# Attention output projection moved to the query PSUM banks, and second-layer weight loads split and spread over later expert blocks

A Trainium2 kernel in raw Bass, reviewed for correctness before it was run.

## The reference

~~~python
import numpy as np
import jax
import jax.numpy as jnp
def _softmax(x, axis=-1):
    return jax.nn.softmax(x, axis=axis)
def _gelu(x):
    return jax.nn.gelu(x, approximate=True)
def _silu(x):
    return jax.nn.silu(x)
def _sigmoid(x):
    return jax.nn.sigmoid(x)
def _layernorm(x, axis=-1, eps=1e-05):
    m = jnp.mean(x, axis=axis, keepdims=True)
    v = jnp.var(x, axis=axis, keepdims=True)
    return (x - m) / jnp.sqrt(v + eps)
def _scatter_add(tgt, idx, src, axis=0):
    return tgt.at[idx].add(src)
def _segment_sum(src, seg, n):
    return jax.ops.segment_sum(src, seg, n)
kernel_name = 'mk_prb_d2_jaxref_r8_c2f5c0'
def setup_inputs(seed: int=0):
    np.random.seed(seed)
    _w = jnp.asarray
    def _L0_attn_setup():
        import jax, jax.numpy as jnp
        import numpy as np
        D_MODEL = 256
        NUM_HEADS = 16
        D_K = D_MODEL // NUM_HEADS
        def _heads(t, B, S):
            return t.reshape(B, S, NUM_HEADS, D_K).transpose(0, 2, 1, 3)
        key = jax.random.key(seed)
        ks = jax.random.split(key, 9)
        s = 1.0 / np.sqrt(D_MODEL)
        x = jax.random.normal(ks[0], (4, 512, D_MODEL), dtype=jnp.float32)
        wq = jax.random.uniform(ks[1], (D_MODEL, D_MODEL), jnp.float32, -s, s)
        bq = jax.random.uniform(ks[2], (D_MODEL,), jnp.float32, -s, s)
        wk = jax.random.uniform(ks[3], (D_MODEL, D_MODEL), jnp.float32, -s, s)
        bk = jax.random.uniform(ks[4], (D_MODEL,), jnp.float32, -s, s)
        wv = jax.random.uniform(ks[5], (D_MODEL, D_MODEL), jnp.float32, -s, s)
        bv = jax.random.uniform(ks[6], (D_MODEL,), jnp.float32, -s, s)
        wo = jax.random.uniform(ks[7], (D_MODEL, D_MODEL), jnp.float32, -s, s)
        bo = jax.random.uniform(ks[8], (D_MODEL,), jnp.float32, -s, s)
        return {'x': x, 'wq': wq, 'bq': bq, 'wk': wk, 'bk': bk, 'wv': wv, 'bv': bv, 'wo': wo, 'bo': bo}
    _L0_attn_in = _L0_attn_setup()
    def _L0_ffn_setup():
        import jax, jax.numpy as jnp
        import numpy as np
        E = 32
        D = 256
        I = 176
        NG = 8
        TKG = 4
        TOPK = 8
        SCALE = 2.5
        SI = I * 2
        def _route(x, router_weight, e_bias):
            T = x.shape[0]
            scores = jax.nn.sigmoid(x @ router_weight.T)
            sfc = scores + e_bias[None, :]
            grp = sfc.reshape(T, NG, E // NG)
            top2, _ = jax.lax.top_k(grp, 2)
            group_scores = top2.sum(-1)
            _, gidx = jax.lax.top_k(group_scores, TKG)
            gmask = jnp.zeros((T, NG), sfc.dtype).at[jnp.arange(T)[:, None], gidx].set(1.0)
            smask = jnp.repeat(gmask, E // NG, axis=1)
            masked = jnp.where(smask > 0, sfc, 0.0)
            _, topk_idx = jax.lax.top_k(masked, TOPK)
            topk_w = jnp.take_along_axis(scores, topk_idx, axis=1)
            topk_w = topk_w / (topk_w.sum(-1, keepdims=True) + 1e-20)
            topk_w = topk_w * SCALE
            combine = jnp.zeros((T, E), scores.dtype).at[jnp.arange(T)[:, None], topk_idx].add(topk_w)
            return combine
        key = jax.random.key(seed)
        ks = jax.random.split(key, 8)
        s = 0.02
        return {'hidden_states': jax.random.normal(ks[0], (2, 256, D), jnp.float32), 'router_weight': jax.random.normal(ks[1], (E, D), jnp.float32) * s, 'e_bias': jnp.zeros((E,), jnp.float32), 'Wg': jax.random.normal(ks[2], (E, I, D), jnp.float32) * s, 'Wu': jax.random.normal(ks[3], (E, I, D), jnp.float32) * s, 'Wd': jax.random.normal(ks[4], (E, D, I), jnp.float32) * s, 'sWg': jax.random.normal(ks[5], (SI, D), jnp.float32) * s, 'sWu': jax.random.normal(ks[6], (SI, D), jnp.float32) * s, 'sWd': jax.random.normal(ks[7], (D, SI), jnp.float32) * s}
    _L0_ffn_in = _L0_ffn_setup()
    def _L1_attn_setup():
        import jax, jax.numpy as jnp
        import numpy as np
        B, L, H, NH = (2, 256, 256, 16)
        K = H // NH
        EPS = 1e-05
        SCALE = K ** (-0.5)
        def _gla(q, k, v, g):
            def step(S, xs):
                q_t, k_t, v_t, g_t = xs
                S = jnp.exp(g_t)[:, :, None] * S + k_t[:, :, None] * v_t[:, None, :]
                o_t = jnp.einsum('bk,bkv->bv', q_t, S)
                return (S, o_t)
            S0 = jnp.zeros((q.shape[0], q.shape[2], v.shape[2]), dtype=q.dtype)
            xs = (jnp.swapaxes(q, 0, 1), jnp.swapaxes(k, 0, 1), jnp.swapaxes(v, 0, 1), jnp.swapaxes(g, 0, 1))
            _, o = jax.lax.scan(step, S0, xs)
            return jnp.swapaxes(o, 0, 1)
        key = jax.random.key(seed)
        k0, k1, k2, k3, k4 = jax.random.split(key, 5)
        std = 0.02
        return {'hidden_states': jax.random.normal(k0, (B, L, H), dtype=jnp.float32), 'Wq': jax.random.normal(k1, (K, H), dtype=jnp.float32) * std, 'Wk': jax.random.normal(k2, (K, H), dtype=jnp.float32) * std, 'Wog': jax.random.normal(k3, (H, H), dtype=jnp.float32) * std, 'Wig': jax.random.normal(k4, (H, H), dtype=jnp.float32) * std, 'g_weight': jnp.ones((H,), dtype=jnp.float32)}
    _L1_attn_in = _L1_attn_setup()
    def _L1_ffn_setup():
        import jax, jax.numpy as jnp
        import numpy as np
        N_EXPERTS = 8
        TOP_K = 2
        N_GROUP = 4
        TOPK_GROUP = 2
        ROUTED_SCALE = 1.0
        def _group_limited_topk(scores):
            T, N = scores.shape
            E = N // N_GROUP
            group_scores = scores.reshape(T, N_GROUP, E).max(axis=-1)
            _, gidx = jax.lax.top_k(group_scores, TOPK_GROUP)
            gmask = jax.nn.one_hot(gidx, N_GROUP, dtype=scores.dtype).sum(1)
            smask = jnp.repeat(gmask, E, axis=1)
            masked = jnp.where(smask > 0, scores, jnp.zeros((), scores.dtype))
            topk_w, topk_i = jax.lax.top_k(masked, TOP_K)
            return (topk_w, topk_i)
        key = jax.random.key(seed)
        ks = jax.random.split(key, 8)
        B, S, H, F, FS, N = (2, 128, 256, 176, 352, N_EXPERTS)
        std = jnp.float32(0.02)
        return {'hidden_states': jax.random.normal(ks[0], (B, S, H), jnp.float32), 'gate_weight': jax.random.normal(ks[1], (N, H), jnp.float32) * std, 'gate_w': jax.random.normal(ks[2], (N, F, H), jnp.float32) * std, 'up_w': jax.random.normal(ks[3], (N, F, H), jnp.float32) * std, 'down_w': jax.random.normal(ks[4], (N, H, F), jnp.float32) * std, 'sh_gate_w': jax.random.normal(ks[5], (FS, H), jnp.float32) * std, 'sh_up_w': jax.random.normal(ks[6], (FS, H), jnp.float32) * std, 'sh_down_w': jax.random.normal(ks[7], (H, FS), jnp.float32) * std}
    _L1_ffn_in = _L1_ffn_setup()
    _d = {'L0_attn_x': _L0_attn_in['x'], 'L0_attn_wq': _L0_attn_in['wq'], 'L0_attn_bq': _L0_attn_in['bq'], 'L0_attn_wk': _L0_attn_in['wk'], 'L0_attn_bk': _L0_attn_in['bk'], 'L0_attn_wv': _L0_attn_in['wv'], 'L0_attn_bv': _L0_attn_in['bv'], 'L0_attn_wo': _L0_attn_in['wo'], 'L0_attn_bo': _L0_attn_in['bo'], 'L0_ffn_router_weight': _L0_ffn_in['router_weight'], 'L0_ffn_e_bias': _L0_ffn_in['e_bias'], 'L0_ffn_Wg': _L0_ffn_in['Wg'], 'L0_ffn_Wu': _L0_ffn_in['Wu'], 'L0_ffn_Wd': _L0_ffn_in['Wd'], 'L0_ffn_sWg': _L0_ffn_in['sWg'], 'L0_ffn_sWu': _L0_ffn_in['sWu'], 'L0_ffn_sWd': _L0_ffn_in['sWd'], 'L1_attn_Wq': _L1_attn_in['Wq'], 'L1_attn_Wk': _L1_attn_in['Wk'], 'L1_attn_Wog': _L1_attn_in['Wog'], 'L1_attn_Wig': _L1_attn_in['Wig'], 'L1_attn_g_weight': _L1_attn_in['g_weight'], 'L1_ffn_gate_weight': _L1_ffn_in['gate_weight'], 'L1_ffn_gate_w': _L1_ffn_in['gate_w'], 'L1_ffn_up_w': _L1_ffn_in['up_w'], 'L1_ffn_down_w': _L1_ffn_in['down_w'], 'L1_ffn_sh_gate_w': _L1_ffn_in['sh_gate_w'], 'L1_ffn_sh_up_w': _L1_ffn_in['sh_up_w'], 'L1_ffn_sh_down_w': _L1_ffn_in['sh_down_w']}
    _x0 = _d['L0_attn_x']
    _d['L0_attn_x'] = jax.random.normal(jax.random.fold_in(jax.random.key(seed), 1), (4, 512, 256), dtype=_x0.dtype)
    del _x0
    return _d
def reference(L0_attn_x, L0_attn_wq, L0_attn_bq, L0_attn_wk, L0_attn_bk, L0_attn_wv, L0_attn_bv, L0_attn_wo, L0_attn_bo, L0_ffn_router_weight, L0_ffn_e_bias, L0_ffn_Wg, L0_ffn_Wu, L0_ffn_Wd, L0_ffn_sWg, L0_ffn_sWu, L0_ffn_sWd, L1_attn_Wq, L1_attn_Wk, L1_attn_Wog, L1_attn_Wig, L1_attn_g_weight, L1_ffn_gate_weight, L1_ffn_gate_w, L1_ffn_up_w, L1_ffn_down_w, L1_ffn_sh_gate_w, L1_ffn_sh_up_w, L1_ffn_sh_down_w):
    def _L0_attn_ref(x, wq, bq, wk, bk, wv, bv, wo, bo):
        import jax, jax.numpy as jnp
        import numpy as np
        D_MODEL = 256
        NUM_HEADS = 16
        D_K = D_MODEL // NUM_HEADS
        def _heads(t, B, S):
            return t.reshape(B, S, NUM_HEADS, D_K).transpose(0, 2, 1, 3)
        B, S, _ = x.shape
        Q = _heads(x @ wq.T + bq, B, S)
        K = _heads(x @ wk.T + bk, B, S)
        V = _heads(x @ wv.T + bv, B, S)
        Q = jax.nn.elu(Q) + 1.0
        K = jax.nn.elu(K) + 1.0
        KV = jnp.einsum('bhsd,bhse->bhde', K, V)
        QKV = jnp.einsum('bhsd,bhde->bhse', Q, KV)
        K_sum = jnp.sum(K, axis=-2)
        QK_sum = jnp.einsum('bhsd,bhd->bhs', Q, K_sum)
        out = QKV / (QK_sum[..., None] + 1e-08)
        out = out.transpose(0, 2, 1, 3).reshape(B, S, D_MODEL)
        return out @ wo.T + bo
    def _L0_ffn_ref(hidden_states, router_weight, e_bias, Wg, Wu, Wd, sWg, sWu, sWd):
        import jax, jax.numpy as jnp
        import numpy as np
        E = 32
        D = 256
        I = 176
        NG = 8
        TKG = 4
        TOPK = 8
        SCALE = 2.5
        SI = I * 2
        def _route(x, router_weight, e_bias):
            T = x.shape[0]
            scores = jax.nn.sigmoid(x @ router_weight.T)
            sfc = scores + e_bias[None, :]
            grp = sfc.reshape(T, NG, E // NG)
            top2, _ = jax.lax.top_k(grp, 2)
            group_scores = top2.sum(-1)
            _, gidx = jax.lax.top_k(group_scores, TKG)
            gmask = jnp.zeros((T, NG), sfc.dtype).at[jnp.arange(T)[:, None], gidx].set(1.0)
            smask = jnp.repeat(gmask, E // NG, axis=1)
            masked = jnp.where(smask > 0, sfc, 0.0)
            _, topk_idx = jax.lax.top_k(masked, TOPK)
            topk_w = jnp.take_along_axis(scores, topk_idx, axis=1)
            topk_w = topk_w / (topk_w.sum(-1, keepdims=True) + 1e-20)
            topk_w = topk_w * SCALE
            combine = jnp.zeros((T, E), scores.dtype).at[jnp.arange(T)[:, None], topk_idx].add(topk_w)
            return combine
        orig = hidden_states.shape
        x = hidden_states.reshape(-1, orig[-1])
        combine = _route(x, router_weight, e_bias)
        def body(acc, ws):
            wg, wu, wd, cw = ws
            h = jax.nn.silu(x @ wg.T) * (x @ wu.T)
            return (acc + cw[:, None] * (h @ wd.T), None)
        acc, _ = jax.lax.scan(body, jnp.zeros_like(x), (Wg, Wu, Wd, combine.T))
        shared = jax.nn.silu(x @ sWg.T) * (x @ sWu.T) @ sWd.T
        return (acc + shared).reshape(orig)
    def _L1_attn_ref(hidden_states, Wq, Wk, Wog, Wig, g_weight):
        import jax, jax.numpy as jnp
        import numpy as np
        B, L, H, NH = (2, 256, 256, 16)
        K = H // NH
        EPS = 1e-05
        SCALE = K ** (-0.5)
        def _gla(q, k, v, g):
            def step(S, xs):
                q_t, k_t, v_t, g_t = xs
                S = jnp.exp(g_t)[:, :, None] * S + k_t[:, :, None] * v_t[:, None, :]
                o_t = jnp.einsum('bk,bkv->bv', q_t, S)
                return (S, o_t)
            S0 = jnp.zeros((q.shape[0], q.shape[2], v.shape[2]), dtype=q.dtype)
            xs = (jnp.swapaxes(q, 0, 1), jnp.swapaxes(k, 0, 1), jnp.swapaxes(v, 0, 1), jnp.swapaxes(g, 0, 1))
            _, o = jax.lax.scan(step, S0, xs)
            return jnp.swapaxes(o, 0, 1)
        x = hidden_states
        q = x @ Wq.T
        k_sig = jax.nn.sigmoid(x @ Wk.T)
        q = jax.nn.silu(q) * SCALE
        gf = jax.nn.log_sigmoid(-k_sig)
        o = _gla(q, k_sig, x, gf)
        go = o @ Wog.T + x @ Wig.T
        rms = o * jax.lax.rsqrt(jnp.mean(o * o, axis=-1, keepdims=True) + EPS) * g_weight
        return rms * go * jax.nn.sigmoid(go)
    def _L1_ffn_ref(hidden_states, gate_weight, gate_w, up_w, down_w, sh_gate_w, sh_up_w, sh_down_w):
        import jax, jax.numpy as jnp
        import numpy as np
        N_EXPERTS = 8
        TOP_K = 2
        N_GROUP = 4
        TOPK_GROUP = 2
        ROUTED_SCALE = 1.0
        def _group_limited_topk(scores):
            T, N = scores.shape
            E = N // N_GROUP
            group_scores = scores.reshape(T, N_GROUP, E).max(axis=-1)
            _, gidx = jax.lax.top_k(group_scores, TOPK_GROUP)
            gmask = jax.nn.one_hot(gidx, N_GROUP, dtype=scores.dtype).sum(1)
            smask = jnp.repeat(gmask, E, axis=1)
            masked = jnp.where(smask > 0, scores, jnp.zeros((), scores.dtype))
            topk_w, topk_i = jax.lax.top_k(masked, TOP_K)
            return (topk_w, topk_i)
        B, S, H = hidden_states.shape
        h = hidden_states.reshape(-1, H)
        logits = h.astype(jnp.float32) @ gate_weight.astype(jnp.float32).T
        scores = jax.nn.softmax(logits, axis=-1)
        topk_w, topk_i = _group_limited_topk(scores)
        topk_w = (topk_w * ROUTED_SCALE).astype(h.dtype)
        wmat = (jax.nn.one_hot(topk_i, N_EXPERTS, dtype=topk_w.dtype) * topk_w[..., None]).sum(axis=1)
        g = jnp.einsum('th,nfh->ntf', h, gate_w)
        u = jnp.einsum('th,nfh->ntf', h, up_w)
        e = jnp.einsum('ntf,nhf->nth', jax.nn.silu(g) * u, down_w)
        routed = jnp.einsum('nth,tn->th', e, wmat)
        sg = h @ sh_gate_w.T
        su = h @ sh_up_w.T
        shared = jax.nn.silu(sg) * su @ sh_down_w.T
        return (routed + shared).reshape(B, S, H)
    x = L0_attn_x
    xn = _layernorm(x, axis=-1)
    x = x + _L0_attn_ref(xn, L0_attn_wq, L0_attn_bq, L0_attn_wk, L0_attn_bk, L0_attn_wv, L0_attn_bv, L0_attn_wo, L0_attn_bo) + _L0_ffn_ref(xn, L0_ffn_router_weight, L0_ffn_e_bias, L0_ffn_Wg, L0_ffn_Wu, L0_ffn_Wd, L0_ffn_sWg, L0_ffn_sWu, L0_ffn_sWd)
    xn = _layernorm(x, axis=-1)
    x = x + _L1_attn_ref(xn, L1_attn_Wq, L1_attn_Wk, L1_attn_Wog, L1_attn_Wig, L1_attn_g_weight) + _L1_ffn_ref(xn, L1_ffn_gate_weight, L1_ffn_gate_w, L1_ffn_up_w, L1_ffn_down_w, L1_ffn_sh_gate_w, L1_ffn_sh_up_w, L1_ffn_sh_down_w)
    return x
_drawn_inputs = setup_inputs
def setup_inputs(seed=0):
    import zlib
    import numpy as np
    out = dict(_drawn_inputs(seed))
    spreads = {'L0_ffn_e_bias': (0.0, 0.627), 'L1_attn_g_weight': (1.0, 0.6)}
    factors = {'L0_attn_wq': 8.0,
     'L0_attn_bq': 41.237,
     'L0_attn_wk': 8.0,
     'L0_attn_bk': 121.826,
     'L0_attn_wv': 3.586,
     'L0_ffn_router_weight': 5.744,
     'L0_ffn_Wg': 4.211,
     'L0_ffn_Wu': 4.093,
     'L0_ffn_Wd': 4.12,
     'L1_attn_Wog': 19.961,
     'L1_ffn_gate_weight': 8.0,
     'L1_ffn_gate_w': 8.0,
     'L1_ffn_up_w': 8.0,
     'L1_ffn_down_w': 8.0,
     'L1_ffn_sh_gate_w': 2.95,
     'L1_ffn_sh_up_w': 2.925,
     'L1_ffn_sh_down_w': 2.926,
     'L1_attn_Wk': 7.5}
    for name, (base, spread) in spreads.items():
        noise = np.random.default_rng([zlib.crc32(name.encode()), seed]).standard_normal(out[name].shape)
        drawn = base * np.exp(spread * noise) if base else spread * noise
        out[name] = jnp.asarray(drawn.astype(out[name].dtype))
    for name, factor in factors.items():
        out[name] = (out[name] * factor).astype(out[name].dtype)
    return out
~~~

## The kernel before

This version passed the check below.

Parts that the change does not touch are left out, as marked.

~~~python
from contextlib import ExitStack
import numpy as np
import concourse.bass as bass
from concourse import mybir
F32 = mybir.dt.float32
F32R = mybir.dt.float32r
I32 = mybir.dt.int32
U32 = mybir.dt.uint32
ALU = mybir.AluOpType
ACT = mybir.ActivationFunctionType
AX_X = mybir.AxisListType.X
P = 128
D = 256
KD = D // P
BATCH, SEQ = 4, 512
T = BATCH * SEQ
BLK = 512
NBLK = T // BLK
NT = T // P
HT = NT // 2
HEAD = 16
NH = P // HEAD
LN_EPS = 1e-5
TINY = 1e-8
# ... lines 25 to 28 left out
SHARED = 2 * F0
SC = 3
FH = F0 // 2
PAIRS = HT * P * TOPK0
NB = PAIRS // P + E0 - 1
SLOTS = NB * P
XB_RING, WD_RING, YB_RING, YK_RING = 4, 3, 3, 6
FILL_ROWS = 5
FILLS = SLOTS // (P * FILL_ROWS)
SCATTERS = HT * TOPK0
FILL_DEPTH, SCATTER_DEPTH = 2, 4
W_EARLY = 13
W_CHUNKS = ((0, W_EARLY), (W_EARLY, 19), (19, 26), (26, E0))
W_PIECES = (1, 6, 7, 6)
EXPERT_BYTES = KD * 2 * F0 * 4
# ... lines 44 to 46 left out
CH = 32
NCH = SEQ // CH
GLA_SCALE = float(HEAD) ** -0.5
QUARTERS = 4
C_ID, C_HEADS, C_CAUSAL, C_NEGL, C_START = 0, P, 2 * P, 3 * P, 4 * P
C_TRI = C_START + SEQ
C_EPS = C_TRI + G1 * G1
C_HSEL = C_EPS + 1
C_THR = C_HSEL + NH
C_PIDX = C_THR + HT
C_ALL = C_PIDX + 1
V_BQ, V_GW, V_ROUTE0 = 0, 2, 4
V_ROUTE1 = V_ROUTE0 + KD * E0
V_ALL = V_ROUTE1 + KD * E1
R_BKV, R_BO, R_EB = 0, 2 * D, 3 * D
R_ALL = R_EB + E0
KVW = P + 2
SW = P + NH
STD_AT, WIDTH_AT, LOGITS_AT, ROUTE_AT = 0, 2, 6, 7
PLACE_AT = ROUTE_AT + 6
TABLE_AT = PLACE_AT + 2
KQ_AT, DECAY_AT, CHUNKS_AT = 0, 2, 8
MEAN_AT = CHUNKS_AT + NCH
OUT_AT = MEAN_AT + NBLK + 1
LAST_STEP = OUT_AT + 4 * NBLK
# ... lines 72 to 76 left out
BLOCKS = [Block(0, _h, _b, True) for _h in range(2) for _b in range(NB)]
# ... lines 78 to 80 left out
ROUTED = []
# ... lines 82 to 88 left out
ALL_BLOCKS = len(BLOCKS)
LAYER0_BLOCKS = 2 * NB
SHARED1 = 2 * HT
GATHERS = 2 * SCATTERS + 2 * SCATTERS1
PREP_AT = (NB + 9 + SCATTERS * 4 // 5, LAYER0_BLOCKS + 3 + (SCATTERS - 1) * 2 // 5 + 1)
COMBINE_AT = {}
# ... lines 95 to 100 left out
RECUR_AT = PREP_AT[1] + LOGITS_AT + 2
END_AT = max(RECUR_AT + LAST_STEP, max(COMBINE_AT) + 1)
SLOT_SUMS_AT = (2, 9)
EXPERT_ROW_AT = (12, 14)
def needed(n):
    return n > 0
def build(nc, x_nat, w_attn, sh_gu, sh_dn, wgu0, wdn0, wgu1, wdn1, sh_gu1, sh_dn1, vecs, rows, consts, w_gla, out):
    with ExitStack() as ctx:
        def sem(name):
            return ctx.enter_context(nc.semaphore(name))
        def f(ap):
            return ap.bitcast(F32)
        banks = ctx.enter_context(nc.psum_tensor("banks", [P, 8, BLK], F32))
# ... lines 114 to 125 left out
        BASE, END = 4224, 229368 // 32 * 32
        XN_AT = BASE
        ACC_AT = XN_AT + 16384
        TOK_AT = ACC_AT + 16384
        W_AT = TOK_AT + 16384
        HI_AT = W_AT + E0 * EXPERT_BYTES
        SP_AT = HI_AT + 2 * 16384
        WD_AT = SP_AT + 14080
        YK_AT = WD_AT + WD_RING * 2 * D * 4
        SMALL_AT = YK_AT + YK_RING * D * 4
# ... lines 136 to 239 left out
        free = region(HI_AT, SP_AT)
        w1_raw = free("w1_raw", [P, KD, 2 * HEAD + 2 * D])
        shw1 = free("shw1", [P, 2, KD, 2 * F0])
        shd1 = free("shd1", [FH, 2, 2, D])
        o_t = free("o_t", [P, KD, T])
        xg = [nc.dram_tensor(f"xg{h}", (SLOTS, D), F32).ap() for h in range(2)]
        yg = [nc.dram_tensor(f"yg{h}", (SLOTS, D), F32).ap() for h in range(2)]
        xg1 = [nc.dram_tensor(f"xg1{h}", (SLOTS1, D), F32).ap() for h in range(2)]
        yg1 = [nc.dram_tensor(f"yg1{h}", (SLOTS1, D), F32).ap() for h in range(2)]
# ... lines 249 to 259 left out
        yk_in = [sem(f"yk_in{s}") for s in range(YK_RING)]
        gla_in = sem("gla_in")
        wgu1_in = sem("wgu1_in")
        shared1_in = sem("shared1_in")
        fill1_in = sem("fill1_in")
        scat1_in = [sem(f"scat1_in{h}") for h in range(2)]
# ... lines 266 to 291 left out
        kv_mm = sem("kv_mm")
        kv_biased = sem("kv_biased")
        kv_min = sem("kv_min")
        kv_exped = sem("kv_exped")
        kv_full = sem("kv_full")
        q_mm = sem("q_mm")
        q_biased = sem("q_biased")
        q_min = sem("q_min")
        q_exped = sem("q_exped")
# ... lines 301 to 307 left out
        projected = sem("projected")
        attn_added = sem("attn_added")
        x_tp = sem("x_tp")
        xt_done = sem("xt_done")
# ... lines 312 to 370 left out
        def _(sp):
            def tokens_in(c):
                sp.dma_start(acc[:, 4 * c:4 * c + 4, :], x_nat[blk(c), :].rearrange("(j p) d -> p j d", p=P))\
                    .then_inc(x_in[c], 16)
            def fill(h):
# ... lines 376 to 393 left out
            fill(0)
            sp.dma_start(w0[:], w_attn).then_inc(w0_in, 16)
            experts_in(0, W_EARLY, 0)
            fill(1)
            for h in range(2):
                for first in range(0, NB1, FILL_ROWS):
                    r = min(FILL_ROWS, NB1 - first)
                    sp.dma_start(xg1[h][first * P:(first + r) * P, :].rearrange("(p r) d -> p (r d)", r=r),
                                 zeros[:, 0:r * D]).then_inc(fill1_in, 16)
            def block_rows(k):
                x, y = (xg, xg1)[k.layer], k.n % XB_RING
                if k.b == 0 and k.layer == 0:
                    for s in range(SCATTER_DEPTH):
                        sp.wait_ge(scat_in[s], 16 * of_ring(SCATTERS * (k.half + 1), s, SCATTER_DEPTH))
# ... lines 408 to 427 left out
                sp.wait_ge(y_done, k.n + 1)
                sp.dma_start(y[k.b * P:(k.b + 1) * P, :], yb[:, k.n % YB_RING, :]).then_inc(y_st[k.n % YB_RING], 16)
            sp.wait_ge(sh_dn_mm, NT)
            sp.wait_ge(slots_done, 2)
            sp.wait_ge(table_done, 2)
            for k in BLOCKS[0:4]:
                block_rows(k)
            for k in BLOCKS[0:2]:
                down_weights(k)
            sp.wait_ge(attn_added, NT)
            sp.wait_ge(wk_done, 2)
            for g in range(ALL_BLOCKS + 1):
                if g >= 1 and BLOCKS[g - 1].routed:
                    block_out(BLOCKS[g - 1])
                if g + 2 < ALL_BLOCKS and BLOCKS[g + 2].routed:
                    down_weights(BLOCKS[g + 2])
                if g + 4 < ALL_BLOCKS and BLOCKS[g + 4].routed:
                    block_rows(BLOCKS[g + 4])
                if W_EARLY + g < E0:
                    e = W_EARLY + g
                    experts_in(e, e + 1, next(c for c, (_, last) in enumerate(W_CHUNKS) if e < last))
                if g == 16:
                    sp.dma_start(shw1[:], sh_gu1).then_inc(shared1_in, 16)
                    sp.dma_start(shd1[:], sh_dn1).then_inc(shared1_in, 16)
                    sp.dma_start(w1_raw[:], w_gla).then_inc(gla_in, 16)
                if g in (NB + 68, NB + 74):
                    e = E1 // 2 * (NB + 68, NB + 74).index(g)
                    sp.wait_ge(gu_mm, NB + 64)
                    sp.dma_start(wgu_1[:, e:e + E1 // 2], wgu1[:, e:e + E1 // 2]).then_inc(wgu1_in, 16)
            for c in range(NBLK):
                sp.wait_ge(y_turned, 2 * c + 2)
                sp.wait_ge(combined, GATHERS if c >= 2 else GATHERS - SCATTERS1)
                sp.dma_start(out[blk(c), :].rearrange("(j p) d -> p j d", p=P), acc[:, 4 * c:4 * c + 4, :])\
                    .then_inc(stored, 16)
            sp.wait_ge(stored, 16 * NBLK)
        @block.gpsimd
        def _(pool):
            v = nc.gpsimd
            v.memset(zeros[:], 0.0).then_inc(zeros_made, 1)
            v.memset(mean_w[:], 1.0 / D)
            v.memset(ones[:], 1.0)
            v.memset(over[:], 1.0)
            v.memset(reset[:], 1.0).then_inc(pool_chain, 1)
            pool.wait_ge(pool_chain, 1)
            v.memset(reset[:, :, 0:1], 0.0).then_inc(const_made, 1)
            v.memset(reset1[:], 1.0).then_inc(pool_chain, 1)
            pool.wait_ge(pool_chain, 2)
            v.memset(reset1[:, :, 0:1], 0.0)
            v.memset(kv[:, :, :, :, P:KVW], 1.0).then_inc(const_made, 1)
            pool.wait_ge(rows_in, 32)
            for c in range(NBLK):
                pool.wait_ge(nat_normed, c + 1)
                x = acc[:, 4 * c:4 * c + 4, :]
                v.tensor_tensor(x, x, row[:, R_BO:R_BO + D].unsqueeze(1).to_broadcast([P, 4, D]), ALU.add)\
                    .then_inc(bo_added, 1)
            def rows_out(h):
                pool.wait_ge(slots_done, h + 1)
                for s in range(FILL_DEPTH):
                    pool.wait_ge(fill_in[s], 16 * of_ring(FILLS * (h + 1), s, FILL_DEPTH))
                for i in range(SCATTERS):
                    t, k = HT * h + i // TOPK0, i % TOPK0
                    n = TOPK0 * t + k
                    s = n % SCATTER_DEPTH
                    if n >= SCATTER_DEPTH:
                        pool.wait_ge(scat_in[s], 16 * (n // SCATTER_DEPTH))
                    if h == 1:
                        pool.wait_ge(gu_mm, 1 + i)
                    elif i < SCATTERS // 2:
                        pool.wait_ge(sh_dn_mm, 5 + i // 3)
                    else:
                        pool.wait_ge(kv_mm, 1 + (i - SCATTERS // 2) // 2)
                    pool.indirect_dma_start(xg[h], bass.IndirectOffsetOnAxis(ap=slot_idx[:, t, k:k + 1], axis=0),
                                            tok[:, t, :], None).then_inc(scat_in[s], 16)
            def outputs_in(layer, h):
# ... lines 502 to 504 left out
                for s in range(YB_RING):
                    pool.wait_ge(y_st[s], 16 * of_ring(done, s, YB_RING))
                for i in range(HT * per):
                    n = HT * per * h + i + 2 * SCATTERS * layer
                    t, k = HT * h + i // per, i % per
                    if n >= YK_RING:
                        pool.wait_ge(combined, n - YK_RING + 1)
                    pool.indirect_dma_start(yk[:, n % YK_RING, :], None, y,
                                            bass.IndirectOffsetOnAxis(ap=idx[:, t, k:k + 1], axis=0))\
                        .then_inc(yk_in[n % YK_RING], 16)
            def rows_out1(h):
                pool.wait_ge(slots1_done, h + 1)
                pool.wait_ge(fill1_in, 16 * 2 * -(-NB1 // FILL_ROWS))
                for t in range(HT * h, HT * h + HT):
                    for k in range(TOPK1):
                        if h == 0:
                            pool.wait_ge(gu_mm, PREP_AT[0] + PLACE_AT + 3 + TOPK1 * t + k)
                        pool.indirect_dma_start(xg1[h], bass.IndirectOffsetOnAxis(ap=slot_idx1[:, t, k:k + 1], axis=0),
                                                tok[:, t, :], None).then_inc(scat1_in[h], 16)
            rows_out(0)
            rows_out(1)
            outputs_in(0, 0)
            rows_out1(0)
            outputs_in(0, 1)
            pool.wait_ge(gu_mm, LAYER0_BLOCKS)
            pool.wait_ge(gla_in, 16)
            for z in (q_bd, k_bd, e_bd):
                v.memset(z[:], 0.0)
            v.memset(s_st[:, 0, :], 0.0).then_inc(bd_clear, 1)
            v.memset(kq[:], 0.0).then_inc(pool_chain, 1)
            pool.wait_ge(pool_chain, 3)
            raw = w1_raw[:, :, 0:2 * HEAD].rearrange("p k (w h) -> p k w h", w=2)
            for b in range(BATCH):
                v.tensor_copy(kq[:, :, :, b, 32 * b:32 * b + HEAD], raw).then_inc(kq_made, 1)
            rows_out1(1)
            outputs_in(1, 0)
            outputs_in(1, 1)
        @block.tensor
        def _(pe):
            eye = cst[:, C_ID:C_ID + P]
            everything = slice(None)
            def to_width(c, k):
                pe.wait_ge(nat_normed, c + 1)
                if c >= 1:
                    pe.wait_ge(normed, 2 * c + k - 1)
                for j in range(4):
                    mm = pe.transpose(bank[6 + k][:, j * P:(j + 1) * P],
# ... lines 552 to 617 left out
            for t in range(NT):
                if t + 1 < NT:
                    shared_gate(t + 1)
                shared_turn(t)
                if t + 1 < NT:
                    shared_up(t + 1)
                shared_down(t)
                if t == 0:
                    pe.wait_ge(score_done, 1)
                    for c in range(2, NBLK):
                        for k in range(KD):
                            to_width(c, k)
                    logits0(1)
                if t in SLOT_SUMS_AT:
                    slot_sums(SLOT_SUMS_AT.index(t))
                if t in EXPERT_ROW_AT:
                    expert_row(EXPERT_ROW_AT.index(t))
            def kv_product(t):
                b, j = divmod(t, 4)
                if t == 0:
                    pe.wait_ge(w0_in, 16)
                    pe.wait_ge(sh_hid, NT)
                if t >= 2:
                    pe.wait_ge(kv_biased, t - 1)
                if b >= 2 and j < 2:
                    pe.wait_ge(attn_added, 4 * (b - 2) + 3 + j)
                for k in range(KD):
                    mm = pe.matmul(bank[j % 2][:], xn[:, k, t * P:(t + 1) * P], w0[:, k, D:3 * D],
                                   start=k == 0, stop=k == 1)
                mm.then_inc(kv_mm, 1)
            def query_product(b, m):
                if b >= 1:
                    pe.wait_ge(q_biased, 2 * (b - 1) + m + 1)
                for k in range(KD):
                    mm = pe.matmul(bank[2 + m][:], w0[:, k, m * P:(m + 1) * P], xn[:, k, blk(b)],
                                   start=k == 0, stop=k == 1)
                mm.then_inc(q_mm, 1)
            def state_product(b, hb):
                pe.wait_ge(kv_full, b + 1)
                if b >= 1:
                    pe.wait_ge(state_masked, 2 * b)
                for j in range(4):
                    mm = pe.matmul(bank[4][:, hb * KVW:hb * KVW + P + 1], kv[:, b % 2, j, hb, 0:P],
                                   kv[:, b % 2, j, 2 + hb, 0:P + 1], start=j == 0, stop=j == 3,
                                   skip_group_check=True)
                mm.then_inc(state_mm, 1)
            def ratio_product(t):
                b, j = divmod(t, 4)
                pe.wait_ge(state_masked, 2 * b + 2)
                pe.wait_ge(q_full, b + 1)
                if t >= 1:
                    pe.wait_ge(attn_nat, t)
                else:
                    pe.wait_ge(sh_added, NT)
                for hb in range(2):
                    mm = pe.matmul(bank[5][:, hb * SW:(hb + 1) * SW], qf[:, b % 2, hb, j * P:(j + 1) * P],
                                   state[:, hb, :], start=True, stop=True, skip_group_check=True)
                mm.then_inc(ratio_mm, 1)
            def attn_turn(b, k):
                pe.wait_ge(attn_nat, 4 * b + 4)
                if b >= 1:
                    pe.wait_ge(attn_turned, 2 * (b - 1) + k + 1)
                elif k == 0:
                    pe.wait_ge(table_done, 2)
                for j in range(4):
                    mm = pe.transpose(bank[6 + k][:, j * P:(j + 1) * P], a_nat[:, j, k * P:(k + 1) * P], eye)
                mm.then_inc(attn_tp, 1)
            def out_product(t):
                b, j = divmod(t, 4)
                pe.wait_ge(attn_turned, 2 * b + 2)
                if j < 2:
                    pe.wait_ge(kv_biased, min(4 * b + 8, NT))
                if t >= 2:
                    pe.wait_ge(attn_added, t - 1)
                for k in range(KD):
                    mm = pe.matmul(bank[j % 2][:, 0:D], at_[:, k, j * P:(j + 1) * P], w0[:, k, 3 * D:4 * D],
                                   start=k == 0, stop=k == 1)
                mm.then_inc(projected, 1)
            def block_turn(k):
                pe.wait_ge(xb_in[k.n % XB_RING], 16 * (k.n // XB_RING + 1))
                if k.n >= 1:
                    pe.wait_ge(xt_done, k.n)
                for c in range(KD):
                    mm = pe.transpose(bank[4][:, c * P:(c + 1) * P], xb[:, k.n % XB_RING, c * P:(c + 1) * P], eye)
                mm.then_inc(x_tp, 1)
            expert = [None, None]
            def block_expert(k):
                if k.layer == 0:
                    expert[k.g % 2] = pe.value_load(table[0:1, k.half, k.b:k.b + 1], min_val=0, max_val=E0 - 1)
                elif k.routed:
                    if k.b == 0:
                        pe.wait_ge(table1_done, k.half + 1)
                    expert[k.g % 2] = pe.value_load(table1[0:1, k.half, k.b:k.b + 1], min_val=0, max_val=E1 - 1)
            def block_up(k, c):
                if c == 0:
                    if k.g >= 2:
                        pe.wait_ge(hid_done, k.g - 1)
                    if k.routed:
                        pe.wait_ge(xt_done, k.n + 1)
                if k.layer == 0:
                    if c == 0:
                        for part, (first, _) in enumerate(W_CHUNKS):
                            if k.g == first:
                                pe.wait_ge(w_in[part], 16 * W_PIECES[part])
                    rows_ = xt[:, k.n % 2, c, :]
                    weights = wgu[:, bass.ds(expert[k.g % 2], 1), c, :].rearrange("p a n -> p (a n)")
                elif k.routed:
                    if c == 0 and k.b == 0:
                        pe.wait_ge(wgu1_in, 32)
                    rows_ = xt[:, k.n % 2, c, :]
                    weights = wgu_1[:, bass.ds(expert[k.g % 2], 1), c, :].rearrange("p a n -> p (a n)")
                else:
                    if c == 0 and k.b == 0:
                        pe.wait_ge(shared1_in, 32)
                        pe.wait_ge(normed1, QUARTERS * (k.half + 1))
                    rows_ = xn[:, c, k.tile * P:(k.tile + 1) * P]
                    weights = shw1[:, k.part, c, :]
                mm = pe.matmul(bank[2 + k.g % 2][:, 0:2 * F0], rows_, weights,
                               start=c == 0, stop=c == 1, skip_group_check=True)
                if c == 1:
                    mm.then_inc(gu_mm, 1)
            def block_hidden_turn(k):
                pe.wait_ge(hid_done, k.g + 1)
                if k.g >= 1:
                    pe.wait_ge(ht_done, k.g)
                for c in range(2):
                    mm = pe.transpose(bank[6][0:FH, c * P:(c + 1) * P], hb_[:, k.g % 2, c * FH:(c + 1) * FH], eye)
                mm.then_inc(ht_tp, 1)
            def block_down(k):
                pe.wait_ge(ht_done, k.g + 1)
                start = k.routed or k.part == 0
                if k.routed:
                    pe.wait_ge(wd_in[k.n % WD_RING], 16 * (k.n // WD_RING + 1))
                if start and k.before:
                    pe.wait_ge(y_done, k.before)
                if start and k.added:
                    pe.wait_ge(sh1_added, k.added)
                for c in range(2):
                    weights = wd[:, k.n % WD_RING, c, :] if k.routed else shd1[:, k.part, c, :]
                    mm = pe.matmul(bank[7][:, 0:D], ht[:, k.g % 2, c, :], weights, start=start and c == 0,
                                   stop=c == 1 and (k.routed or k.part == 1), skip_group_check=True)
                mm.then_inc(d_mm, 1)
            for b in range(BATCH + 1):
                if b < BATCH:
                    kv_product(4 * b)
                    kv_product(4 * b + 1)
                for j in range(4):
                    if b < BATCH and j < 2:
                        kv_product(4 * b + 2 + j)
                    if b >= 1:
                        ratio_product(4 * (b - 1) + j)
                if b < BATCH:
                    query_product(b, 0)
                    query_product(b, 1)
                if b >= 1:
                    attn_turn(b - 1, 0)
                    attn_turn(b - 1, 1)
                if b < BATCH:
                    state_product(b, 0)
                    state_product(b, 1)
# ... lines 778 to 781 left out
            def prepare(h, n, end):
                if end == 1:
                    return
                if WIDTH_AT <= n < LOGITS_AT:
# ... lines 786 to 788 left out
                    if u:
                        pe.wait_ge(normed1, u)
                    if h and q == 0:
                        pe.wait_ge(table1_done, 1)
                    for k in range(KD):
# ... lines 794 to 818 left out
            def recurrence_product(w):
                pe.wait_ge(normed1, 2 * QUARTERS)
                pe.wait_ge(kq_made, BATCH)
                for b in range(BATCH):
                    for k in range(KD):
                        mm = pe.matmul(bank[w][:], kq[:, k, w, b, :], xn[:, k, blk(b)],
                                       start=b == 0 and k == 0, stop=b == 3 and k == 1, skip_group_check=True)
                mm.then_inc(gla_kq_mm, 1)
            def chunk_front(i):
# ... lines 828 to 862 left out
            def gate_product(c, m):
# ... lines 864 to 868 left out
                for k in range(KD):
                    pe.matmul(bank[m][:], w1_raw[:, k, 2 * HEAD + D + m * P:2 * HEAD + D + (m + 1) * P],
                              xn[:, k, blk(c)], start=k == 0, stop=False, skip_group_check=True)
                for k in range(KD):
                    mm = pe.matmul(bank[m][:], w1_raw[:, k, 2 * HEAD + m * P:2 * HEAD + (m + 1) * P],
                                   o_t[:, k, blk(c)], start=False, stop=k == 1, skip_group_check=True)
                mm.then_inc(go_mm, 1)
# ... lines 876 to 886 left out
            def recur(n, end):
# ... lines 888 to 896 left out
                elif OUT_AT <= n < LAST_STEP:
                    c, part = divmod(n - OUT_AT, 4)
                    if part < 2:
                        gate_product(c, part)
                    else:
                        output_turn(c, part - 2)
            def steps(g, end):
                for h in range(2):
# ... lines 905 to 912 left out
            for g in range(END_AT):
# ... lines 914 to 920 left out
                if g + 2 < ALL_BLOCKS:
                    block_expert(BLOCKS[g + 2])
                if g + 2 < ALL_BLOCKS and BLOCKS[g + 2].routed:
                    block_turn(BLOCKS[g + 2])
                steps(g, 0)
# ... lines 926 to 929 left out
        def _(act):
# ... lines 931 to 975 left out
            def query_bias(b, m):
# ... lines 977 to 980 left out
                v.activation(qf[:, b % 2, m, :], bank[2 + m], ACT.Identity, bias=vec[:, V_BQ + m:V_BQ + m + 1])\
                    .then_inc(q_biased, 1)
            def query_exp(b):
                act.wait_ge(q_min, 2 * b + 2)
                e = qx[:].rearrange("p m n -> p (m n)")
                v.activation(e, e, ACT.Exp).then_inc(q_exped, 1)
            def attn_out(b, k):
                act.wait_ge(attn_tp, 2 * b + k + 1)
                if b >= 1:
                    act.wait_ge(projected, 4 * b)
                v.copy(at_[:, k, :], bank[6 + k]).then_inc(attn_turned, 1)
            for b in range(BATCH + 1):
                if b < BATCH:
# ... lines 994 to 1089 left out
        def _(dve):
# ... lines 1091 to 1096 left out
            def stats(tiles):
                for t in tiles:
                    last = v.bn_stats(bn[:, t, :], acc[:, t, :])
                link(last)
                for t in tiles:
                    last = v.bn_aggr(mean_var[:, t, :], bn[:, t, :])
                return last
            def normalise(t, out):
                return v.tensor_scalar(out, acc[:, t, :], mean_var[:, t, 0:1], rstd[:, t:t + 1],
                                       ALU.subtract, ALU.mult)
            def norm_stats(c):
# ... lines 1108 to 1115 left out
            def route0(h, piece):
# ... lines 1117 to 1120 left out
                if piece == 0:
# ... lines 1122 to 1126 left out
                    v.tensor_tensor(hi, four[:, :, :, :, 0], four[:, :, :, :, 1], ALU.max)
                    link(v.tensor_tensor(lo, four[:, :, :, :, 0], four[:, :, :, :, 1], ALU.min))
                    one, two, three_ = pairs_[:, 1, 0, :, :, 0], pairs_[:, 1, 0, :, :, 1], pairs_[:, 1, 1, :, :, 0]
                    v.tensor_tensor(one, hi[:, :, :, 0], hi[:, :, :, 1], ALU.max)
                    v.tensor_tensor(two, hi[:, :, :, 0], hi[:, :, :, 1], ALU.min)
                    link(v.tensor_tensor(three_, lo[:, :, :, 0], lo[:, :, :, 1], ALU.max))
                    link(v.tensor_tensor(two, two, three_, ALU.max))
# ... lines 1134 to 1192 left out
            def block_experts(h):
                link(v.tensor_scalar(is_end[:, h], ends[:, h], cst[:, C_PIDX:C_PIDX + 1], None, ALU.is_le))
                link(v.tensor_reduce(e_col[:, h], is_end[:, h], AX_X, ALU.add))
                v.tensor_scalar(e_col[:, h], e_col[:, h], float(E0 - 1), None, ALU.min).then_inc(expert_done, 1)
            def expert_table(h):
                dve.wait_ge(table_mm, h + 1)
# ... lines 1199 to 1207 left out
            ROUTING = {
# ... lines 1209 to 1232 left out
            def shared_add(t):
                dve.wait_ge(sh_dn_mm, t + 1)
                dve.wait_ge(bo_added, t // 4 + 1)
                v.tensor_tensor(acc[:, t, :], bank[5 + t % 2][:, 0:D], acc[:, t, :], ALU.add)\
                    .then_inc(sh_added, 1)
            for c in range(2):
# ... lines 1239 to 1254 left out
            def kv_bias(t):
# ... lines 1256 to 1259 left out
                v.tensor_tensor(kv[:, b % 2, j, :, 0:P], bank[j % 2].rearrange("p (g n) -> p g n", n=P),
                                row[:, R_BKV:R_BKV + 2 * D].rearrange("p (g n) -> p g n", n=P), ALU.add)\
                    .then_inc(kv_biased, 1)
                dve.wait_ge(kv_biased, t + 1)
                v.tensor_scalar(kvx[:, j, :].rearrange("p (g n) -> p g n", n=P), kv[:, b % 2, j, 0:2, 0:P],
                                0.0, None, ALU.min).then_inc(kv_min, 1)
            def query_min(b, m):
                u = 2 * b + m
                dve.wait_ge(q_biased, u + 1)
                v.tensor_scalar(qx[:, m, :], qf[:, b % 2, m, :], 0.0, None, ALU.min).then_inc(q_min, 1)
            def elu_plus_one(values, exps):
                return v.scalar_tensor_tensor(out=values, in0=values, scalar=0.0, in1=exps,
# ... lines 1272 to 1279 left out
                elu_plus_one(qf[:, b % 2], qx[:]).then_inc(q_full, 1)
            def mask_state(b, hb):
                dve.wait_ge(state_mm, 2 * b + 2)
                if b >= 1:
                    dve.wait_ge(ratio_mm, 4 * b)
                own_ = bank[4][:, hb * KVW:hb * KVW + P + 1]
                v.tensor_tensor(state[:, hb, 0:P], own_[:, 0:P], cst[:, C_HEADS:C_HEADS + P], ALU.mult)
                v.tensor_scalar(state[:, hb, P:SW], cst[:, C_HSEL:C_HSEL + NH], own_[:, P:P + 1], None,
                                ALU.mult).then_inc(state_masked, 1)
            def ratio(t):
                both = bank[5][:, 0:2 * SW].rearrange("p (a n) -> p a n", a=2)
                dve.wait_ge(ratio_mm, t + 1)
                link(v.tensor_scalar(inv[:], both[:, :, P:SW], TINY, None, ALU.add))
                link(v.reciprocal(inv[:], inv[:]))
                if t >= 4:
                    dve.wait_ge(attn_tp, t // 4 * 2)
                v.tensor_tensor(a_nat[:, t % 4].rearrange("p (a h e) -> p a h e", a=2, h=NH),
                                both[:, :, 0:P].rearrange("p a (h e) -> p a h e", h=NH),
                                inv[:].unsqueeze(3).to_broadcast([P, 2, NH, HEAD]), ALU.mult).then_inc(attn_nat, 1)
            def attn_add(t):
                dve.wait_ge(projected, t + 1)
                v.tensor_tensor(acc[:, t, :], bank[t % 2][:, 0:D], acc[:, t, :], ALU.add).then_inc(attn_added, 1)
            for b in range(BATCH + 1):
                if b < BATCH:
                    kv_bias(4 * b)
                    kv_bias(4 * b + 1)
                for j in range(4):
                    if b < BATCH and j < 2:
                        kv_bias(4 * b + 2 + j)
                    if b >= 1:
                        ratio(4 * (b - 1) + j)
                if b < BATCH:
                    query_min(b, 0)
                    query_min(b, 1)
                    keys_full(b)
                    queries_full(b)
                    mask_state(b, 0)
                    mask_state(b, 1)
                if b >= 1:
                    for j in range(4):
                        attn_add(4 * (b - 1) + j)
                if b < 2:
                    slot_weights(b)
# ... lines 1323 to 1333 left out
            def block_shared(k):
                dve.wait_ge(d_mm, k.g + 1)
                v.tensor_tensor(acc[:, k.tile, :], bank[7][:, 0:D], acc[:, k.tile, :], ALU.add).then_inc(sh1_added, 1)
            def combine(n):
                layer = int(n >= 2 * SCATTERS)
                t, k = divmod(n - 2 * SCATTERS * layer, (TOPK0, TOPK1)[layer])
                dve.wait_ge(yk_in[n % YK_RING], 16 * (n // YK_RING + 1))
                if n:
                    dve.wait_ge(combined, n)
                v.scalar_tensor_tensor(out=acc[:, t, :], in0=yk[:, n % YK_RING, :],
                                       scalar=(wk, wk1)[layer][:, t, k:k + 1], in1=acc[:, t, :],
                                       op0=ALU.mult, op1=ALU.add).then_inc(combined, 1)
                if layer == 0 and k == TOPK0 - 1:
                    dve.wait_ge(combined, n + 1)
                    last = stats((t,))
# ... lines 1349 to 1362 left out
            def route1(h, n):
# ... lines 1364 to 1420 left out
                elif n == PLACE_AT + 1:
                    link(v.tensor_scalar(is_end1[:], ends1[:], cst[:, C_PIDX:C_PIDX + 1], None, ALU.is_le))
                    link(v.tensor_reduce(e_col1[:, h], is_end1[:], AX_X, ALU.add))
                    v.tensor_scalar(e_col1[:, h], e_col1[:, h], float(E1 - 1), None, ALU.min)\
                        .then_inc(expert1_done, 1)
                elif n == TABLE_AT:
# ... lines 1427 to 1434 left out
            def prepare(h, n, end):
# ... lines 1436 to 1447 left out
                route1(h, n)
            def decays(part):
                decay, first = std[:, 0, :], std[:, 1, :]
                starts = cst[:, C_START:C_START + SEQ]
                h = SEQ // 2
                if part == 0:
                    dve.wait_ge(gla_act, 3)
                    link(v.tensor_tensor(first, decay, starts, ALU.mult))
                    link(v.tensor_tensor(decay, decay, first, ALU.subtract))
                    link(v.tensor_tensor_scan(run[:], decay, first, 0.0, ALU.mult, ALU.add))
                elif part == 1:
                    link(v.reciprocal(first[:, 0:h], run[:, 0:h]))
                elif part == 2:
                    link(v.reciprocal(first[:, h:SEQ], run[:, h:SEQ]))
                elif part == 3:
                    v.scalar_tensor_tensor(out=rec_q[:], in0=rec_q[:], scalar=GLA_SCALE, in1=run[:],
                                           op0=ALU.mult, op1=ALU.mult)
# ... lines 1465 to 1469 left out
                else:
                    dve.wait_ge(decays_done, 1)
                    dve.wait_ge(bd_clear, 1)
                    for b in range(2 * (part - 4), 2 * (part - 4) + 2):
                        r = slice(32 * b, 32 * b + 32)
                        for dst, src in ((q_bd, rec_q[:]), (k_bd, rec_k[:]), (e_bd, decay)):
                            cp = v.tensor_copy(dst[r, :, b, :], src[r, :].rearrange("p (c s) -> p c s", s=CH))
                    if part == 5:
                        cp.then_inc(gla_ready, 1)
            def chunk_values(i):
                if i >= 2:
                    dve.wait_ge(v_tp, i - 1)
                v.tensor_copy(x_chunk[:, i % 2], xn[:].rearrange("p k (b c s) -> p c k b s", b=BATCH, s=CH)[:, i])\
                    .then_inc(chunk_in, 1)
            def chunk_scores(i):
# ... lines 1485 to 1506 left out
            def output_add(c, a):
                dve.wait_ge(y1_tp, 2 * c + a + 1)
                for j in range(2):
                    t = 4 * c + 2 * a + j
                    last = v.scalar_tensor_tensor(out=acc[:, t, :], in0=bank[5][:, j * D:(j + 1) * D],
                                                  scalar=rms[:, t:t + 1], in1=acc[:, t, :],
                                                  op0=ALU.mult, op1=ALU.add)
                last.then_inc(y_turned, 1)
# ... lines 1515 to 1580 left out
def kernel(**inputs):
# ... lines 1582 to 1611 left out
    for name, v in data.items():
        arrays[f"in_{name}"] = v
        args[name] = nc.dram_tensor(f"in_{name}", v.shape, mybir.dt.from_np(v.dtype), kind="ExternalInput").ap()
    args["out"] = nc.dram_tensor("out", (T, D), F32, kind="ExternalOutput").ap()
# ... lines 1616 to 1619 left out
~~~

## The change

The attention output products move from PSUM banks 0 and 1, which the key/value products use, to banks 2 and 3, which the query products use. Key/value products for a later batch then need not wait for the previous output to be added into the residual, and the bank waits move to the query and output products. The loads of the second layer's shared-expert and GLA weights are also cut into five smaller transfers, issued at blocks 32 to 56 instead of all at block 16. The completion counts that consumers wait for rise to match.

~~~diff
--- before.py
+++ after.py
@@ -445,12 +445,16 @@
                     block_rows(BLOCKS[g + 4])
                 if W_EARLY + g < E0:
                     e = W_EARLY + g
                     experts_in(e, e + 1, next(c for c, (_, last) in enumerate(W_CHUNKS) if e < last))
-                if g == 16:
-                    sp.dma_start(shw1[:], sh_gu1).then_inc(shared1_in, 16)
+                if g in (32, 38):
+                    part = (32, 38).index(g)
+                    sp.dma_start(shw1[:, part], sh_gu1[:, part]).then_inc(shared1_in, 16)
+                if g == 44:
                     sp.dma_start(shd1[:], sh_dn1).then_inc(shared1_in, 16)
-                    sp.dma_start(w1_raw[:], w_gla).then_inc(gla_in, 16)
+                if g in (50, 56):
+                    k = (50, 56).index(g)
+                    sp.dma_start(w1_raw[:, k], w_gla[:, k]).then_inc(gla_in, 16)
                 if g in (NB + 68, NB + 74):
                     e = E1 // 2 * (NB + 68, NB + 74).index(g)
                     sp.wait_ge(gu_mm, NB + 64)
                     sp.dma_start(wgu_1[:, e:e + E1 // 2], wgu1[:, e:e + E1 // 2]).then_inc(wgu1_in, 16)
@@ -526,9 +530,9 @@
             outputs_in(0, 0)
             rows_out1(0)
             outputs_in(0, 1)
             pool.wait_ge(gu_mm, LAYER0_BLOCKS)
-            pool.wait_ge(gla_in, 16)
+            pool.wait_ge(gla_in, 32)
             for z in (q_bd, k_bd, e_bd):
                 v.memset(z[:], 0.0)
             v.memset(s_st[:, 0, :], 0.0).then_inc(bd_clear, 1)
             v.memset(kq[:], 0.0).then_inc(pool_chain, 1)
@@ -638,17 +642,17 @@
                     pe.wait_ge(w0_in, 16)
                     pe.wait_ge(sh_hid, NT)
                 if t >= 2:
                     pe.wait_ge(kv_biased, t - 1)
-                if b >= 2 and j < 2:
-                    pe.wait_ge(attn_added, 4 * (b - 2) + 3 + j)
                 for k in range(KD):
                     mm = pe.matmul(bank[j % 2][:], xn[:, k, t * P:(t + 1) * P], w0[:, k, D:3 * D],
                                    start=k == 0, stop=k == 1)
                 mm.then_inc(kv_mm, 1)
             def query_product(b, m):
                 if b >= 1:
                     pe.wait_ge(q_biased, 2 * (b - 1) + m + 1)
+                if b >= 2:
+                    pe.wait_ge(attn_added, 4 * (b - 2) + 3 + m)
                 for k in range(KD):
                     mm = pe.matmul(bank[2 + m][:], w0[:, k, m * P:(m + 1) * P], xn[:, k, blk(b)],
                                    start=k == 0, stop=k == 1)
                 mm.then_inc(q_mm, 1)
@@ -685,13 +689,13 @@
             def out_product(t):
                 b, j = divmod(t, 4)
                 pe.wait_ge(attn_turned, 2 * b + 2)
                 if j < 2:
-                    pe.wait_ge(kv_biased, min(4 * b + 8, NT))
+                    pe.wait_ge(q_biased, min(2 * (b + 1) + j + 1, 2 * BATCH))
                 if t >= 2:
                     pe.wait_ge(attn_added, t - 1)
                 for k in range(KD):
-                    mm = pe.matmul(bank[j % 2][:, 0:D], at_[:, k, j * P:(j + 1) * P], w0[:, k, 3 * D:4 * D],
+                    mm = pe.matmul(bank[2 + j % 2][:, 0:D], at_[:, k, j * P:(j + 1) * P], w0[:, k, 3 * D:4 * D],
                                    start=k == 0, stop=k == 1)
                 mm.then_inc(projected, 1)
             def block_turn(k):
                 pe.wait_ge(xb_in[k.n % XB_RING], 16 * (k.n // XB_RING + 1))
@@ -727,9 +731,9 @@
                     rows_ = xt[:, k.n % 2, c, :]
                     weights = wgu_1[:, bass.ds(expert[k.g % 2], 1), c, :].rearrange("p a n -> p (a n)")
                 else:
                     if c == 0 and k.b == 0:
-                        pe.wait_ge(shared1_in, 32)
+                        pe.wait_ge(shared1_in, 48)
                         pe.wait_ge(normed1, QUARTERS * (k.half + 1))
                     rows_ = xn[:, c, k.tile * P:(k.tile + 1) * P]
                     weights = shw1[:, k.part, c, :]
                 mm = pe.matmul(bank[2 + k.g % 2][:, 0:2 * F0], rows_, weights,
@@ -1297,9 +1301,9 @@
                                 both[:, :, 0:P].rearrange("p a (h e) -> p a h e", h=NH),
                                 inv[:].unsqueeze(3).to_broadcast([P, 2, NH, HEAD]), ALU.mult).then_inc(attn_nat, 1)
             def attn_add(t):
                 dve.wait_ge(projected, t + 1)
-                v.tensor_tensor(acc[:, t, :], bank[t % 2][:, 0:D], acc[:, t, :], ALU.add).then_inc(attn_added, 1)
+                v.tensor_tensor(acc[:, t, :], bank[2 + t % 2][:, 0:D], acc[:, t, :], ALU.add).then_inc(attn_added, 1)
             for b in range(BATCH + 1):
                 if b < BATCH:
                     kv_bias(4 * b)
                     kv_bias(4 * b + 1)
~~~

## The check

The check is the build for the chip, then a run in the instruction-level simulator with its race detector on. The run must end, and the outputs must be finite and agree with the reference within bounds. The ways it can end:

A. it passes
B. a data race: two accesses to the same memory (SBUF, PSUM or DRAM) that nothing orders, a PSUM bank conflict among them
C. a semaphore race: a wait that different increments can meet, or an increment or clear that is not ordered with a wait and can change what the wait sees
D. deadlock or hang: instructions wait on each other for ever, whether the build finds the cycle, the simulator stops, or the run times out
E. NaN or inf turns up in an output or on the way
F. wrong values: finite, but they differ from the reference by more than the check allows
G. a read of memory that was never written or still holds another tile's data, or an access out of bounds
H. the build refuses the kernel: no space, an operand or instruction that the hardware rules do not allow, or a check of the builder such as low-precision accumulation
I. the chip stops the program with an error

## The review, before the run

**Weight loads, safe.**
- `shared1_in` now gets two increments for `shw1` and one for `shd1`, 3 × 16 = 48, and the only visible wait is `wait_ge(shared1_in, 48)`.
- `gla_in` gets 2 × 16 = 32, and Pool waits for 32. Both waits ask for the full total, so a partial count from two DMAs in flight cannot satisfy them.
- The PE reads `w1_raw` only after `kq_made`, which Pool raises after its `gla_in` wait.
- `shw1[:, part]` is [P, KD, 2·F0] and `w1_raw[:, k]` is [P, 544]. Each pair of slices covers its whole tensor.
- The loads still follow `sp.wait_ge(attn_added, NT)` in SP order, later than before. Their consumers come after block 56, so no cycle forms.

**Banks 0 and 1, safe.** Only `kv_product` writes them in this phase, and only `kv_bias` reads them. `wait_ge(kv_biased, t - 1)` covers the reader two tiles back. At t = 0, `sh_hid` covers the earlier phase.

**Banks 2 and 3 inside the attention loop, safe.**
- In iteration b+1 the PE order is `query_product(b+1, m)`, then `out_product(4b+j)`.
- For j < 2, `out_product` needs ACT's `query_bias(b+1, j)` finished, which is count 2(b+1)+j+1. The new wait asks for exactly that, capped at 8 for the last batch.
- For t ≥ 2, `wait_ge(attn_added, t - 1)` covers `attn_add(t-2)`, which used the same bank.
- `query_product(b, m)` for b ≥ 2 follows `attn_add(4(b-2)+2+m)`, count 4(b-2)+3+m, as written.
- `attn_add` reads `bank[2 + t % 2]`, matching the producer because 4b is even.
- The dropped `kv_biased` wait is already implied by `state_product`'s wait on `kv_full`.

**Deadlock.** `query_product(2, 0)` waits for `attn_added` 3. DVE reaches that in its iteration 1, fed by `out_product(2)` in PE iteration 1. No cycle.

**Exit from attention into the expert blocks, the least trusted place.** `block_up` writes `bank[2 + k.g % 2]`. Blocks 0 and 1 therefore write banks 2 and 3, which the last output products have just filled for `attn_add(14)` and `attn_add(15)`.

The last PE wait on that counter is in `out_product(15)`, `attn_added >= 14`. It covers `attn_add(0..13)` only. Block 0 needs 15 and block 1 needs 16.

For k.g < 2, `block_up` skips the `hid_done` wait. What remains is `xt_done >= k.n + 1` and the weight semaphore `w_in[0]`. The first four `block_rows` are issued by SP before its own `attn_added` wait, so `xb_in` gives no order either.

Before the change this was harmless. The last readers of banks 2 and 3 were ACT's `query_bias(3, m)`, and `ratio_product`'s wait on `q_full` ordered those.

Only the engine that raises `xt_done` can now close the gap. If DVE copies `bank[4]` into `xt`, its program order puts that copy after `attn_add(15)`. If ACT does it, nothing orders the PE write against the DVE read.

That code is not shown. ACT already evacuates the attention transposes (`v.copy(at_[:, k, :], bank[6 + k])`), and DVE takes the down-projection results in `block_shared`. That makes ACT the likelier owner. The Trainium skill's PSUM page says such a pair on one bank and quadrant is not arbitrated, so it needs a semaphore. A wait for `attn_added >= NT` before the first `block_up` would settle it.

**Numerics.** Products, operands and accumulation flags are unchanged; only the bank differs.

Chances: A 42%, B 49%, C 2%, D 2%, E 0.5%, F 1.5%, G 1%, H 1.5%, I 0.5%.

Forecast: B

## The result

The version failed with a data race.

~~~text
PsumBankConflict: PSUM bank conflict (core 0): PE WRITE(banks) and the earlier DVE READ(banks) both use PSUM bank 2, partitions 0-31, and nothing orders them: the earlier instruction is DVE instruction #363 and engine PE is only synchronized with DVE instructions through #362. Two engines may not access one 2048-byte PSUM bank within the same 32-partition quadrant at the same time, reads included and whether or not their bytes overlap (here partitions 0-127 on DVE and 0-127 on PE): the bank is one single-ported RAM per partition and the hardware does not arbitrate. On trn2 the NEFF runs to completion and NRT reports TRAINIUM_NC_ERROR_TYPE_PSUM_COLLISION (NRT_EXEC_COMPLETED_WITH_ERR, code 1004), a colliding read can return corrupted data and a colliding Activation or DVE write is mostly dropped; measured for every pairing of a PE write, an Activation read or write and a DVE read or write in one block, clean across quadrants and across banks. Order the two with a semaphore wait, or put them on different banks. (neuron-cc's scheduler fences such pairs, in a pass concourse does not run; Tile serializes the accesses to each PSUM bank.)
Prior Instruction I-19978 : DVE TensorTensor wait:S[projected]>=15 out=[dt.float32@acc_50_set+3584:[[4096, 128], [1, 256]]] in=[dt.float32@banks_set+1024:[[4096, 128], [1, 256]], dt.float32@acc_50_set+3584:[[4096, 128], [1, 256]]] op=AluOpType.add  update:S[attn_added]++1
Current Instruction I-6926 :  PE Matmult out=[dt.float32@banks_set+1024:[[4096, 128], [1, 352]]] in=[dt.float32@wgu_52_set:R[PE_tmp_6924][[22528, 128], [1, 352]], dt.float32@xt_89_set:[[512, 128], [1, 128]]] start_tensor_calc=True stop_tensor_calc=False tile_size=(128, 128) tile_position=(0, 0) 
~~~

## The repair

A later version passed the same check. Against the failing version:

~~~diff
--- before.py
+++ after.py
@@ -710,18 +710,20 @@
                     expert[k.g % 2] = pe.value_load(table[0:1, k.half, k.b:k.b + 1], min_val=0, max_val=E0 - 1)
                 elif k.routed:
                     if k.b == 0:
                         pe.wait_ge(table1_done, k.half + 1)
                     expert[k.g % 2] = pe.value_load(table1[0:1, k.half, k.b:k.b + 1], min_val=0, max_val=E1 - 1)
             def block_up(k, c):
                 if c == 0:
                     if k.g >= 2:
                         pe.wait_ge(hid_done, k.g - 1)
+                    else:
+                        pe.wait_ge(attn_added, NT)
                     if k.routed:
                         pe.wait_ge(xt_done, k.n + 1)
                 if k.layer == 0:
                     if c == 0:
                         for part, (first, _) in enumerate(W_CHUNKS):
                             if k.g == first:
                                 pe.wait_ge(w_in[part], 16 * W_PIECES[part])
                     rows_ = xt[:, k.n % 2, c, :]
                     weights = wgu[:, bass.ds(expert[k.g % 2], 1), c, :].rearrange("p a n -> p (a n)")
~~~

## Why

**The fault.** The change moves the output products to banks 2 and 3:

`mm = pe.matmul(bank[2 + j % 2][:, 0:D], at_[:, k, j * P:(j + 1) * P], w0[:, k, 3 * D:4 * D],`

It moves their reader with them: `v.tensor_tensor(acc[:, t, :], bank[2 + t % 2][:, 0:D], ...)` in `attn_add`. The next user of those banks after the attention phase is `block_up`, which writes `bank[2 + k.g % 2]`. Its guard against earlier readers is `if k.g >= 2: pe.wait_ge(hid_done, k.g - 1)`. For blocks 0 and 1 that guard is skipped, and no visible wait in `block_up` names the earlier readers of the banks.

**The message, counted out.**
- The DVE instruction waits for `projected >= 15`. `attn_add(t)` waits for t + 1, so t = 14. Its `acc` offset of 3584 is 14 × 256, which agrees. `banks_set+1024` is 2 × 512 fp32, so it reads bank 2.
- The PE matmul writes the same offset, 352 columns wide, which is 2·F0. The row stride of its weights, 22528, is 32 × 2 × 352, so they are `wgu`, the layer-0 experts. `start` is true, `stop` is false and `xt` has no offset, so c = 0 and the block is even. The first even block is g = 0, hence `block_up` of block 0.
- The last visible wait of PE on `attn_added` before it is in `out_product(15)`: `pe.wait_ge(attn_added, t - 1)`, that is 14. It covers `attn_add(0)` to `attn_add(13)`. The four `attn_add` calls of a batch are consecutive, so #362 fits `attn_add(13)` and #363 is `attn_add(14)`.

So DVE may still be reading bank 2 when PE starts the first expert product there. Block 1 has the same gap against `attn_add(15)` on bank 3. The run stopped before reaching it.

The other waits of `block_up` do not help. The message shows that `xt_done >= 1` and the weight semaphore bring PE no later than DVE #362. Whoever raises `xt_done`, that increment does not carry the completion of `attn_add(14)`.

Before the change, the last attention-phase readers of banks 2 and 3 were ACT's `query_bias` calls. DVE's query steps follow them, and PE waits for those through `pe.wait_ge(q_full, b + 1)` in `ratio_product`. The missing guard for g < 2 did no harm then.

**The repair.** It adds two lines to `block_up`:

`else:`
`    pe.wait_ge(attn_added, NT)`

NT is 16, and DVE reaches 16 only when `attn_add(15)` is complete. Both reads are then finished before block 0 writes bank 2 or block 1 writes bank 3. The wait at g = 0 covers both banks, so the one at g = 1 is already met. Blocks from g = 2 on follow in PE's program order. This is a true ordering between the reader and the next writer, so it cures the fault rather than silencing the check.

It adds no cycle: `attn_add(15)` waits for `projected >= 16`, which `out_product(15)` raises earlier in PE's code. The repaired version passed.

**What has nothing to do with it.** The split loads of `shw1`, `shd1` and `w1_raw`, the totals 48 and 32, and the moved waits in `kv_product`, `query_product` and `out_product` are unchanged by the repair, and that version passed.

**Not settled.** Which engine raises `xt_done` is not shown. No run tries a weaker wait, such as 15 for block 0 and 16 for block 1 (not run).

## On a chip

It could do harm on a chip: the Trainium skill's PSUM page says the hardware does not arbitrate a TensorE write against a VectorE read in one bank and quadrant, reports error 1004, and can hand the reader wrong data. The tool message says the same. Whether the two accesses overlap in time in this kernel was not run on a chip; without overlap, PE writing first would still put expert products in place of the attention output that `attn_add(14)` reads.

## The review in hindsight

The review was right in letter, place and mechanism. The deciding step was to follow banks 2 and 3 out of the attention loop to their next user and subtract the counts: "The last PE wait on that counter is in `out_product(15)`, `attn_added >= 14`. It covers `attn_add(0..13)` only. Block 0 needs 15 and block 1 needs 16." The message names exactly `attn_add(14)` on bank 2 against an expert matmul.

It also saw that `block_up` skips its `hid_done` wait for `k.g < 2`, and explained why the old bank assignment did not need one. The wait it proposed, `attn_added >= NT` before the first `block_up`, is the repair.

The 42% left on a pass came from one open point: whether the engine that raises `xt_done` does so after `attn_add(15)` in its own order. The copy into `xt` is among the lines left out, so the doubt was fair. Its inference that ACT is the likelier owner agrees with the message, though the run proves only that `xt_done` does not order PE past `attn_add(13)`.

## What to carry to other kernels

When a product is moved to other PSUM banks, list the users of those banks after the phase ends as well as inside its loop, and find the wait that orders the last reader before the next writer. Look hardest at guards of the form `if g >= 2`: the first trips lean on whatever the previous phase left ordered, and that changes with the bank. Compare the last count waited for with the count the final readers raise; a ring of two banks whose producer waits for `t - 1` leaves the last two readers uncovered by that wait at the exit.
